# Filler matmuls in the late delta-rule steps of the tensor engine, and an earlier index copy for the final expert scatter

A Trainium2 kernel in raw Bass, reviewed for correctness before it was run.

## The reference

~~~python
import numpy as np
import jax
import jax.numpy as jnp
def _softmax(x, axis=-1):
    return jax.nn.softmax(x, axis=axis)
def _gelu(x):
    return jax.nn.gelu(x, approximate=True)
def _silu(x):
    return jax.nn.silu(x)
def _sigmoid(x):
    return jax.nn.sigmoid(x)
def _layernorm(x, axis=-1, eps=1e-05):
    m = jnp.mean(x, axis=axis, keepdims=True)
    v = jnp.var(x, axis=axis, keepdims=True)
    return (x - m) / jnp.sqrt(v + eps)
def _scatter_add(tgt, idx, src, axis=0):
    return tgt.at[idx].add(src)
def _segment_sum(src, seg, n):
    return jax.ops.segment_sum(src, seg, n)
kernel_name = 'mk_sandwich_d1_jaxref_r4_a33b64'
def setup_inputs(seed: int=0):
    np.random.seed(seed)
    _w = jnp.asarray
    def _L0_attn_setup():
        import jax, jax.numpy as jnp
        import numpy as np
        CHUNK = 64
        L2_EPS = 1e-06
        RMS_EPS = 1e-05
        def _silu(x):
            return x * jax.nn.sigmoid(x)
        def _causal_shared_conv(x, w):
            K = w.shape[0]
            T = x.shape[1]
            xp = jnp.pad(x, ((0, 0), (K - 1, 0), (0, 0)))
            out = w[0] * xp[:, 0:T, :]
            for j in range(1, K):
                out = out + w[j] * xp[:, j:j + T, :]
            return out
        def _l2norm(x):
            return x * jax.lax.rsqrt(jnp.sum(x * x, axis=-1, keepdims=True) + L2_EPS)
        def _delta_rule_chunk(q, k, v, beta, chunk=CHUNK):
            B, H, T, dk = q.shape
            dv = v.shape[-1]
            q = q * dk ** (-0.5)
            nC = T // chunk
            q = q.reshape(B, H, nC, chunk, dk)
            k = k.reshape(B, H, nC, chunk, dk)
            v = v.reshape(B, H, nC, chunk, dv)
            beta = beta.reshape(B, H, nC, chunk)
            k_beta = k * beta[..., None]
            v_beta = v * beta[..., None]
            A = jnp.einsum('bhncd,bhnmd->bhncm', k_beta, k)
            stril = jnp.tril(jnp.ones((chunk, chunk), bool), -1)
            M = jnp.where(stril, A, 0.0) + jnp.eye(chunk, dtype=q.dtype)
            u = jax.scipy.linalg.solve_triangular(M, v_beta, lower=True)
            w = jax.scipy.linalg.solve_triangular(M, k_beta, lower=True)
            tril_incl = jnp.tril(jnp.ones((chunk, chunk), bool))
            def step(S, inp):
                q_i, k_i, u_i, w_i = inp
                u_i = u_i - jnp.einsum('bhcd,bhde->bhce', w_i, S)
                attn = jnp.where(tril_incl, jnp.einsum('bhcd,bhmd->bhcm', q_i, k_i), 0.0)
                o_i = jnp.einsum('bhcd,bhde->bhce', q_i, S) + jnp.einsum('bhcm,bhme->bhce', attn, u_i)
                S = S + jnp.einsum('bhcd,bhce->bhde', k_i, u_i)
                return (S, o_i)
            xs = tuple((jnp.moveaxis(t, 2, 0) for t in (q, k, u, w)))
            S0 = jnp.zeros((B, H, dk, dv), q.dtype)
            _, o = jax.lax.scan(step, S0, xs)
            return jnp.moveaxis(o, 0, 2).reshape(B, H, T, dv)
        key = jax.random.key(seed)
        ks = jax.random.split(key, 10)
        B, T, D, H = (2, 1024, 512, 16)
        sc = 0.02
        return {'x': jax.random.normal(ks[0], (B, T, D), jnp.float32), 'Wq': jax.random.normal(ks[1], (D, D), jnp.float32) * sc, 'Wk': jax.random.normal(ks[2], (D, D), jnp.float32) * sc, 'Wv': jax.random.normal(ks[3], (D, D), jnp.float32) * sc, 'Wb': jax.random.normal(ks[4], (D, H), jnp.float32) * sc, 'Wo': jax.random.normal(ks[5], (D, D), jnp.float32) * sc, 'conv_q': jax.random.normal(ks[6], (4,), jnp.float32) * 0.5, 'conv_k': jax.random.normal(ks[7], (4,), jnp.float32) * 0.5, 'conv_v': jax.random.normal(ks[8], (4,), jnp.float32) * 0.5, 'onorm_w': jnp.ones((D // H,), jnp.float32)}
    _L0_attn_in = _L0_attn_setup()
    def _L0_ffn_setup():
        import math
        import jax, jax.numpy as jnp
        import numpy as np
        from jax import lax
        D = 512
        I = 256
        E = 32
        K = 4
        NG = 8
        TKG = 3
        NSH = 2
        SCALE = 2.5
        CF = 1.25
        B, S = (2, 512)
        def _router(x, router_w, e_bias):
            scores = jax.nn.sigmoid(x @ router_w.T)
            sc = scores + e_bias[None, :]
            T = x.shape[0]
            gs = sc.reshape(T, NG, E // NG)
            group_scores = lax.top_k(gs, 2)[0].sum(-1)
            _, gidx = lax.top_k(group_scores, TKG)
            gmask = jnp.zeros((T, NG), sc.dtype).at[jnp.arange(T)[:, None], gidx].set(1.0)
            smask = jnp.repeat(gmask, E // NG, axis=1)
            masked = jnp.where(smask > 0, sc, 0.0)
            _, topk_idx = lax.top_k(masked, K)
            topk_w = jnp.take_along_axis(scores, topk_idx, axis=1)
            topk_w = topk_w / (topk_w.sum(-1, keepdims=True) + 1e-20)
            topk_w = topk_w * SCALE
            return (topk_idx.astype(jnp.int32), topk_w)
        def _moe_forward(hidden_states, router_w, e_bias, W_gate, W_up, W_down, shared_gate, shared_up, shared_down):
            b, s, d = hidden_states.shape
            T = b * s
            C = int(math.ceil(CF * T / E))
            EC = E * C
            x = hidden_states.reshape(T, d)
            topk_idx, topk_w = _router(x, router_w, e_bias)
            expert_flat = topk_idx.reshape(-1)
            w_flat = topk_w.reshape(-1)
            tok_flat = jnp.repeat(jnp.arange(T, dtype=jnp.int32), K)
            sort_ix = jnp.argsort(expert_flat)
            e_sorted = expert_flat[sort_ix]
            tok_s = tok_flat[sort_ix]
            w_s = w_flat[sort_ix]
            counts = jnp.zeros(E, jnp.int32).at[e_sorted].add(1)
            group_start = jnp.concatenate([jnp.zeros(1, jnp.int32), jnp.cumsum(counts)[:-1].astype(jnp.int32)])
            pos = jnp.arange(T * K, dtype=jnp.int32) - group_start[e_sorted]
            valid = pos < C
            dest = e_sorted * C + jnp.where(valid, pos, 0)
            slots_token = jnp.zeros(EC, jnp.int32).at[dest].add(jnp.where(valid, tok_s, 0))
            slots_w = jnp.zeros(EC, w_s.dtype).at[dest].add(jnp.where(valid, w_s, 0.0))
            Xp = x[slots_token].reshape(E, C, d)
            G = jnp.einsum('ecd,edi->eci', Xp, W_gate)
            U = jnp.einsum('ecd,edi->eci', Xp, W_up)
            Y = jnp.einsum('eci,eid->ecd', jax.nn.silu(G) * U, W_down)
            Yf = Y.reshape(EC, d) * slots_w[:, None]
            out = jnp.zeros((T, d), x.dtype).at[slots_token].add(Yf)
            shared = jax.nn.silu(x @ shared_gate.T) * (x @ shared_up.T) @ shared_down.T
            return (out + shared).reshape(b, s, d)
        key = jax.random.key(seed)
        ks = jax.random.split(key, 8)
        def rn(k, shape, scale=0.02):
            return jax.random.normal(k, shape, jnp.float32) * scale
        return {'hidden_states': jax.random.normal(ks[0], (B, S, D), jnp.float32), 'router_w': rn(ks[1], (E, D)), 'e_bias': jnp.zeros((E,), jnp.float32), 'W_gate': rn(ks[2], (E, D, I)), 'W_up': rn(ks[3], (E, D, I)), 'W_down': rn(ks[4], (E, I, D)), 'shared_gate': rn(ks[5], (I * NSH, D)), 'shared_up': rn(ks[6], (I * NSH, D)), 'shared_down': rn(ks[7], (D, I * NSH))}
    _L0_ffn_in = _L0_ffn_setup()
    _d = {'L0_attn_x': _L0_attn_in['x'], 'L0_attn_Wq': _L0_attn_in['Wq'], 'L0_attn_Wk': _L0_attn_in['Wk'], 'L0_attn_Wv': _L0_attn_in['Wv'], 'L0_attn_Wb': _L0_attn_in['Wb'], 'L0_attn_Wo': _L0_attn_in['Wo'], 'L0_attn_conv_q': _L0_attn_in['conv_q'], 'L0_attn_conv_k': _L0_attn_in['conv_k'], 'L0_attn_conv_v': _L0_attn_in['conv_v'], 'L0_attn_onorm_w': _L0_attn_in['onorm_w'], 'L0_ffn_router_w': _L0_ffn_in['router_w'], 'L0_ffn_e_bias': _L0_ffn_in['e_bias'], 'L0_ffn_W_gate': _L0_ffn_in['W_gate'], 'L0_ffn_W_up': _L0_ffn_in['W_up'], 'L0_ffn_W_down': _L0_ffn_in['W_down'], 'L0_ffn_shared_gate': _L0_ffn_in['shared_gate'], 'L0_ffn_shared_up': _L0_ffn_in['shared_up'], 'L0_ffn_shared_down': _L0_ffn_in['shared_down']}
    _x0 = _d['L0_attn_x']
    _d['L0_attn_x'] = jax.random.normal(jax.random.fold_in(jax.random.key(seed), 1), (2, 1024, 512), dtype=_x0.dtype)
    del _x0
    return _d
def reference(L0_attn_x, L0_attn_Wq, L0_attn_Wk, L0_attn_Wv, L0_attn_Wb, L0_attn_Wo, L0_attn_conv_q, L0_attn_conv_k, L0_attn_conv_v, L0_attn_onorm_w, L0_ffn_router_w, L0_ffn_e_bias, L0_ffn_W_gate, L0_ffn_W_up, L0_ffn_W_down, L0_ffn_shared_gate, L0_ffn_shared_up, L0_ffn_shared_down):
    def _L0_attn_ref(x, Wq, Wk, Wv, Wb, Wo, conv_q, conv_k, conv_v, onorm_w):
        import jax, jax.numpy as jnp
        import numpy as np
        CHUNK = 64
        L2_EPS = 1e-06
        RMS_EPS = 1e-05
        def _silu(x):
            return x * jax.nn.sigmoid(x)
        def _causal_shared_conv(x, w):
            K = w.shape[0]
            T = x.shape[1]
            xp = jnp.pad(x, ((0, 0), (K - 1, 0), (0, 0)))
            out = w[0] * xp[:, 0:T, :]
            for j in range(1, K):
                out = out + w[j] * xp[:, j:j + T, :]
            return out
        def _l2norm(x):
            return x * jax.lax.rsqrt(jnp.sum(x * x, axis=-1, keepdims=True) + L2_EPS)
        def _delta_rule_chunk(q, k, v, beta, chunk=CHUNK):
            B, H, T, dk = q.shape
            dv = v.shape[-1]
            q = q * dk ** (-0.5)
            nC = T // chunk
            q = q.reshape(B, H, nC, chunk, dk)
            k = k.reshape(B, H, nC, chunk, dk)
            v = v.reshape(B, H, nC, chunk, dv)
            beta = beta.reshape(B, H, nC, chunk)
            k_beta = k * beta[..., None]
            v_beta = v * beta[..., None]
            A = jnp.einsum('bhncd,bhnmd->bhncm', k_beta, k)
            stril = jnp.tril(jnp.ones((chunk, chunk), bool), -1)
            M = jnp.where(stril, A, 0.0) + jnp.eye(chunk, dtype=q.dtype)
            u = jax.scipy.linalg.solve_triangular(M, v_beta, lower=True)
            w = jax.scipy.linalg.solve_triangular(M, k_beta, lower=True)
            tril_incl = jnp.tril(jnp.ones((chunk, chunk), bool))
            def step(S, inp):
                q_i, k_i, u_i, w_i = inp
                u_i = u_i - jnp.einsum('bhcd,bhde->bhce', w_i, S)
                attn = jnp.where(tril_incl, jnp.einsum('bhcd,bhmd->bhcm', q_i, k_i), 0.0)
                o_i = jnp.einsum('bhcd,bhde->bhce', q_i, S) + jnp.einsum('bhcm,bhme->bhce', attn, u_i)
                S = S + jnp.einsum('bhcd,bhce->bhde', k_i, u_i)
                return (S, o_i)
            xs = tuple((jnp.moveaxis(t, 2, 0) for t in (q, k, u, w)))
            S0 = jnp.zeros((B, H, dk, dv), q.dtype)
            _, o = jax.lax.scan(step, S0, xs)
            return jnp.moveaxis(o, 0, 2).reshape(B, H, T, dv)
        B, T, D = x.shape
        H = Wb.shape[1]
        dk = Wq.shape[1] // H
        dv = Wv.shape[1] // H
        q = _silu(_causal_shared_conv(x @ Wq, conv_q))
        k = _silu(_causal_shared_conv(x @ Wk, conv_k))
        v = _silu(_causal_shared_conv(x @ Wv, conv_v))
        beta = jax.nn.sigmoid(x @ Wb)
        qh = _l2norm(q.reshape(B, T, H, dk)).transpose(0, 2, 1, 3)
        kh = _l2norm(k.reshape(B, T, H, dk)).transpose(0, 2, 1, 3)
        vh = v.reshape(B, T, H, dv).transpose(0, 2, 1, 3)
        o = _delta_rule_chunk(qh, kh, vh, beta.transpose(0, 2, 1))
        o = o.transpose(0, 2, 1, 3)
        o = o * jax.lax.rsqrt(jnp.mean(o * o, axis=-1, keepdims=True) + RMS_EPS) * onorm_w
        return o.reshape(B, T, H * dv) @ Wo
    def _L0_ffn_ref(hidden_states, router_w, e_bias, W_gate, W_up, W_down, shared_gate, shared_up, shared_down):
        import math
        import jax, jax.numpy as jnp
        import numpy as np
        from jax import lax
        D = 512
        I = 256
        E = 32
        K = 4
        NG = 8
        TKG = 3
        NSH = 2
        SCALE = 2.5
        CF = 1.25
        B, S = (2, 512)
        def _router(x, router_w, e_bias):
            scores = jax.nn.sigmoid(x @ router_w.T)
            sc = scores + e_bias[None, :]
            T = x.shape[0]
            gs = sc.reshape(T, NG, E // NG)
            group_scores = lax.top_k(gs, 2)[0].sum(-1)
            _, gidx = lax.top_k(group_scores, TKG)
            gmask = jnp.zeros((T, NG), sc.dtype).at[jnp.arange(T)[:, None], gidx].set(1.0)
            smask = jnp.repeat(gmask, E // NG, axis=1)
            masked = jnp.where(smask > 0, sc, 0.0)
            _, topk_idx = lax.top_k(masked, K)
            topk_w = jnp.take_along_axis(scores, topk_idx, axis=1)
            topk_w = topk_w / (topk_w.sum(-1, keepdims=True) + 1e-20)
            topk_w = topk_w * SCALE
            return (topk_idx.astype(jnp.int32), topk_w)
        def _moe_forward(hidden_states, router_w, e_bias, W_gate, W_up, W_down, shared_gate, shared_up, shared_down):
            b, s, d = hidden_states.shape
            T = b * s
            C = int(math.ceil(CF * T / E))
            EC = E * C
            x = hidden_states.reshape(T, d)
            topk_idx, topk_w = _router(x, router_w, e_bias)
            expert_flat = topk_idx.reshape(-1)
            w_flat = topk_w.reshape(-1)
            tok_flat = jnp.repeat(jnp.arange(T, dtype=jnp.int32), K)
            sort_ix = jnp.argsort(expert_flat)
            e_sorted = expert_flat[sort_ix]
            tok_s = tok_flat[sort_ix]
            w_s = w_flat[sort_ix]
            counts = jnp.zeros(E, jnp.int32).at[e_sorted].add(1)
            group_start = jnp.concatenate([jnp.zeros(1, jnp.int32), jnp.cumsum(counts)[:-1].astype(jnp.int32)])
            pos = jnp.arange(T * K, dtype=jnp.int32) - group_start[e_sorted]
            valid = pos < C
            dest = e_sorted * C + jnp.where(valid, pos, 0)
            slots_token = jnp.zeros(EC, jnp.int32).at[dest].add(jnp.where(valid, tok_s, 0))
            slots_w = jnp.zeros(EC, w_s.dtype).at[dest].add(jnp.where(valid, w_s, 0.0))
            Xp = x[slots_token].reshape(E, C, d)
            G = jnp.einsum('ecd,edi->eci', Xp, W_gate)
            U = jnp.einsum('ecd,edi->eci', Xp, W_up)
            Y = jnp.einsum('eci,eid->ecd', jax.nn.silu(G) * U, W_down)
            Yf = Y.reshape(EC, d) * slots_w[:, None]
            out = jnp.zeros((T, d), x.dtype).at[slots_token].add(Yf)
            shared = jax.nn.silu(x @ shared_gate.T) * (x @ shared_up.T) @ shared_down.T
            return (out + shared).reshape(b, s, d)
        return _moe_forward(hidden_states, router_w, e_bias, W_gate, W_up, W_down, shared_gate, shared_up, shared_down)
    x = L0_attn_x
    x = x + _layernorm(_L0_attn_ref(_layernorm(x, axis=-1), L0_attn_Wq, L0_attn_Wk, L0_attn_Wv, L0_attn_Wb, L0_attn_Wo, L0_attn_conv_q, L0_attn_conv_k, L0_attn_conv_v, L0_attn_onorm_w), axis=-1)
    x = x + _layernorm(_L0_ffn_ref(_layernorm(x, axis=-1), L0_ffn_router_w, L0_ffn_e_bias, L0_ffn_W_gate, L0_ffn_W_up, L0_ffn_W_down, L0_ffn_shared_gate, L0_ffn_shared_up, L0_ffn_shared_down), axis=-1)
    return x
_drawn_inputs = setup_inputs
def setup_inputs(seed=0):
    import zlib
    import numpy as np
    out = dict(_drawn_inputs(seed))
    spreads = {'L0_attn_onorm_w': (1.0, 0.2), 'L0_ffn_e_bias': (0.0, 0.1)}
    factors = {}
    for name, (base, spread) in spreads.items():
        noise = np.random.default_rng([zlib.crc32(name.encode()), seed]).standard_normal(out[name].shape)
        drawn = base * np.exp(spread * noise) if base else spread * noise
        out[name] = jnp.asarray(drawn.astype(out[name].dtype))
    for name, factor in factors.items():
        out[name] = (out[name] * factor).astype(out[name].dtype)
    return out
~~~

## The kernel before

This version passed the check below.

Parts that the change does not touch are left out, as marked.

~~~python
from contextlib import ExitStack
import concourse.bass as bass
from concourse import mybir
F32 = mybir.dt.float32
BF16 = mybir.dt.bfloat16
I32 = mybir.dt.int32
U32 = mybir.dt.uint32
ALU = mybir.AluOpType
ACT = mybir.ActivationFunctionType
AX_X = mybir.AxisListType.X
P = 128
B, SEQ, D = 2, 1024, 512
H, DK = 16, 32
TT = 128
STEPS = SEQ // TT
KT = D // P
CT = H * DK // P
HT = P // DK
CH = 32
HB = CH // 2
J = TT // CH
COLS = B * TT
I8 = CT * B
G = I8 * J
TAPS = 4
HALO = TAPS - 1
NE, EI = 32, 256
NG, EG = 8, 4
TOPG, TOPK = 3, 4
SCALE = 2.5
NT = B * STEPS
NTOK = B * SEQ
CAP = -(-5 * NTOK // (4 * NE))
FF = 512
FT = FF // P
LN_EPS, L2_EPS, RMS_EPS = 1e-5, 1e-6, 1e-5
SMALL = 1 + HT + 4
RING = 6
PIECES = dict(X=1, H=1, O=1, G=4, P=12, W=8, E=8, F=8, V=4, Y=4)
BANKS = dict(X=2, H=2, O=2, G=4, P=6, W=2, E=2, F=2, V=1, Y=1)
FILL = ["BXRWW", "WWW", "WWW", "PP", "GPP", "GFF", "GFF", "GFF", "FFPP", "HPP", "PP", "VVVV", "YYYY", "PP", "", "EEEEOEEEE"]
FILLS = {0: ["BGGGGXPPPPPPPPPPPP"],
# ... lines 43 to 78 left out
JOBS = all_jobs()
# ... lines 80 to 93 left out
def step_part(nc, ctx, dram, shared):
    def sb(name, shape, dt=F32):
        return ctx.enter_context(nc.sbuf_tensor(name, shape, dt))
    def sem(name):
        return ctx.enter_context(nc.semaphore(name))
    (x, Wq, Wk, Wv, Wb, Wo, conv_q, conv_k, conv_v, onorm_w, router_w, e_bias,
     s_gate, s_up, s_down, x2_d, h_d, acc_d, side_d, beta_d) = dram
    wring, ident, eps_ln, iota_e = shared["wring"], shared["ident"], shared["eps_ln"], shared["iota_e"]
    before, ones, slots_i, spare, tile_1, token = (shared[n] for n in ("before", "ones", "slots_i", "spare", "tile_1", "token"))
    route_m, pick_of, w_part = shared["route_m"], shared["pick_of"], shared["w_part"]
    ffn_w, late = shared["ffn_w"], shared["late"]
    wqkv = wring[:, :].rearrange("p (s k n) -> p s k n", s=3, k=KT)
    wb = sb("wb", [P, KT, H])
    wb_h = sb("wb_h", [P, KT, H])
# ... lines 108 to 123 left out
    shift = sb("shift", [P, 3, B])
    xnT = sb("xnT", [P, KT, COLS])
    pre = sb("pre", [P, 3, I8, HALO + TT])
    cv = sb("cv", [P, 3, I8, TT])
    sig = sb("sig", [P, 3, I8 * TT])
    b16 = sb("b16", [H, COLS])
    beta = sb("beta", [P, CH])
    kqs = [sb(f"kq{n}", [P, G, 2, CH]) for n in range(2)]
# ... lines 132 to 153 left out
    h = sb("h", [P, B, D])
    hT, sh_h = (late[:, n * KT * COLS:(n + 1) * KT * COLS].rearrange("p (k c) -> p k c", k=KT) for n in range(2))
    acc_sb = late[:, 2 * KT * COLS:2 * KT * COLS + B * D].rearrange("p (b d) -> p b d", b=B)
    score = sb("score", [P, STEPS, B, NE])
    ROUTED = 2
    MT = ROUTED * B
# ... lines 160 to 177 left out
    banks = [ctx.enter_context(nc.psum_tensor(f"bank{n}", [P, 512], F32)) for n in range(8)]
# ... lines 179 to 243 left out
    def _(sp):
        sp.dma_start(x_in[:, :, :], x[:, 0:TT, :].rearrange("b p d -> p b d")).then_inc(x_loaded, 16)
        sp.dma_start(wqkv[:, 1, :, :], Wk.rearrange("(k p) n -> p k n", p=P)).then_inc(proj_in[1], 16)
        for n, w in ((1, conv_k), (0, conv_q), (2, conv_v)):
            sp.dma_start(taps[:, n, :], w.rearrange("(o n) -> o n", o=1).to_broadcast([P, TAPS])).then_inc(taps_in, 16)
        for n, w in ((0, Wq), (2, Wv)):
            sp.dma_start(wqkv[:, n, :, :], w.rearrange("(k p) n -> p k n", p=P)).then_inc(proj_in[n], 16)
        sp.dma_start(wb[:, :, :], Wb.rearrange("(k p) n -> p k n", p=P)).then_inc(wb_in, 16)
        small = [(ebias[:, :], e_bias.rearrange("(o n) -> o n", o=1).to_broadcast([P, NE]))]
# ... lines 253 to 307 left out
    def _(pool):
        g = nc.gpsimd
        g.memset(eps_ln[:, :], LN_EPS)
        g.memset(ident[:, :], 0.0).then_inc(first_go, 1)
        pool.wait_ge(first_go, 1)
        g.affine_select(out=ident[:, :], in_=ident[:, :], compare_op=ALU.not_equal, fill=1.0,
                        base=0, pattern=[[-1, P]], channel_multiplier=1).then_inc(first_consts, 1)
        g.memset(headsm[:, :], 0.0)
# ... lines 316 to 319 left out
        g.memset(eps_rms[:, :], RMS_EPS * DK * L2_EPS)
        g.iota(iota_g[:, :], pattern=[[1, NG]], base=0, channel_multiplier=0, allow_small_or_imprecise_dtypes=True)
        g.iota(iota_e[:, :], pattern=[[1, NE]], base=0, channel_multiplier=0, allow_small_or_imprecise_dtypes=True)
        g.memset(before[:, :], 1.0)
        g.memset(ones[:, :], 1.0)
        g.iota(slots_i[:, :], pattern=[[1, CAP]], base=0, channel_multiplier=0, allow_small_or_imprecise_dtypes=True)
        g.iota(spare[:, :], pattern=[[0, 1]], base=NTOK + P, channel_multiplier=1, allow_small_or_imprecise_dtypes=True)
        g.iota(tile_1[:, :], pattern=[[1, NT]], base=1, channel_multiplier=0, allow_small_or_imprecise_dtypes=True)
        g.iota(token[:, :], pattern=[[0, 1]], base=0, channel_multiplier=1, allow_small_or_imprecise_dtypes=True)
        g.memset(acc_sb[:, :, :], 0.0).then_inc(consts_go, 1)
        pool.wait_ge(consts_go, 1)
        made = [1]
        def alone(ins):
            made[0] += 1
            ins.then_inc(consts_go, 1)
            pool.wait_ge(consts_go, made[0])
        for n in range(HT):
            alone(g.memset(headsm[quad(n), quad(n)], 1.0 / DK))
            alone(g.affine_select(out=upto[quad(n), :], in_=upto[quad(n), :], compare_op=ALU.is_ge, fill=0.0,
                                  base=0, pattern=[[1, CH]], channel_multiplier=-1))
        g.affine_select(out=before[:, :], in_=before[:, :], compare_op=ALU.is_gt, fill=0.0,
                        base=0, pattern=[[1, P]], channel_multiplier=-1).then_inc(consts, 1)
        pool.wait_ge(wb_in, 16)
        for kt in range(KT):
            ins = g.tensor_copy(wb_h[:, kt, :].rearrange("p (a c) -> p a c", c=CT), wb[:, kt, :].rearrange("p (c a) -> p a c", c=CT))
        ins.then_inc(heads_ready, 1)
    @block.tensor
    def _(pe):
        te = nc.tensor
        def turn_x(s):
            pe.wait_ge(xn_ready, s + 1)
            for n in range(2):
                ring.wait_free(pe, "X", s, n)
                bank = ring.bank("X", s, n)
                for k in range(2):
                    for b in range(B):
                        kt = 2 * n + k
                        m = te.transpose(bank[:, k * COLS + b * TT:k * COLS + (b + 1) * TT], x_in[:, b, kt * P:(kt + 1) * P], ident[:, :])
                m.then_inc(ring.full("X", s, n), 1)
        def betas(s):
            pe.wait_ge(heads_ready, 1)
            pe.wait_ge(xnT_ready, 2 * (s + 1))
            if s > 1:
                pe.wait_ge(o_out, J * (s - 1))
            for kt in range(KT):
                m = te.matmul(ps_c[1][0:H, COLS:2 * COLS], wb_h[:, kt, :], xnT[:, kt, :], start=(kt == 0), stop=(kt == KT - 1))
            m.then_inc(beta_done, 1)
        def project(s, n, c):
            w, half = (1, 0, 2)[n // 2], n % 2
            if c == 0:
                pe.wait_ge(xnT_ready, 2 * (s + 1))
                pe.wait_ge(proj_in[w], 16)
                ring.wait_free(pe, "P", s, n)
            bank = ring.bank("P", s, n)
            ct = 2 * half + c
            for kt in range(KT):
                m = te.matmul(bank[:, c * COLS:(c + 1) * COLS], wqkv[:, w, kt, ct * P:(ct + 1) * P], xnT[:, kt, :],
                              start=(kt == 0), stop=(kt == KT - 1))
            if c == 1:
                m.then_inc(ring.full("P", s, n), 1)
        def gram(s, j):
            kq = kqs[s % 2]
            pe.wait_ge(kq_ready, 2 * (s + 1))
            ring.wait_free(pe, "G", s, j)
            bank = ring.bank("G", s, j)
            for i in range(I8):
                for hh in range(HT):
                    m = te.matmul(bank[quad(hh), i * 64:(i + 1) * 64], kq[quad(hh), i * J + j, 0, :], kq[quad(hh), i * J + j, :, :].rearrange("p a c -> p (a c)"),
                                  start=True, stop=True)
            m.then_inc(ring.full("G", s, j), 1)
        def core(s, fill):
            kq, gram_q = kqs[s % 2], 1 + s % 2
            for j in range(J):
                now, here, aside = state[j % 2], ps_c[j % 2], ps_c[(j + 1) % 2]
                if j == 0:
                    pe.wait_ge(kq_ready, 2 * (s + 1))
                if J * s + j > 0:
                    pe.wait_ge(state_ready, J * s + j)
                for i in range(I8):
                    for hh in range(HT):
                        m = te.matmul(here[quad(hh), i * 64:(i + 1) * 64], now[quad(hh), i, :], kq[quad(hh), i * J + j, :, :].rearrange("p a c -> p (a c)"),
                                      start=(i == 0), stop=False, skip_group_check=True)
                m.then_inc(ks_done, 1)
                fill(4 * j)
                if j == 0:
                    pe.wait_ge(beta_ready, min(s + 2, STEPS))
                    if s >= 2:
                        pe.wait_ge(score_ready, s - 1)
                    pe.wait_ge(inv_ready, s + 1)
                if J * s + j > 0:
                    pe.wait_ge(o_out, J * s + j)
                pe.wait_ge(resid_ready, J * s + j + 1)
                for i in range(I8):
                    for hh in range(HT):
                        m = te.matmul(aside[quad(hh), i * DK:(i + 1) * DK], invT[quad(hh), i * J + j, :], resid[quad(hh), i, :], start=True, stop=True)
                m.then_inc(solved, 1)
                fill(4 * j + 1)
                pe.wait_ge(unew_ready, J * s + j + 1)
                if J * s + j < J * STEPS - 1:
                    for i in range(I8):
                        for hh in range(HT):
                            m = te.matmul(aside[quad(hh), i * DK:(i + 1) * DK], k_tok[quad(hh), i * J + j, :], unew[quad(hh), i, :], start=True, stop=True)
                    m.then_inc(ds_done, 1)
                fill(4 * j + 2)
                for i in range(I8):
                    for hh in range(HT):
                        m = te.matmul(here[quad(hh), i * 64 + DK:(i + 1) * 64], unew[quad(hh), i, :], grams[quad(hh), gram_q, i * J + j, :],
                                      start=False, stop=(i == I8 - 1), skip_group_check=True)
                m.then_inc(o_done, 1)
                fill(4 * j + 3)
        def stay_awake(count):
            for n in range(count):
                te.matmul(ps_c[0][:, :], ident[:, :], wo[:, n % CT, :], start=True, stop=True)
        def output_squares(s):
            pe.wait_ge(sums_ready, s + 1)
            for half in range(2):
                ring.wait_free(pe, "O", s, half)
                bank = ring.bank("O", s, half)
                for c in range(2):
                    cols = slice((2 * half + c) * COLS, (2 * half + c + 1) * COLS)
                    m = te.matmul(bank[:, c * COLS:(c + 1) * COLS], headsm[:, :], o_r[:, cols], start=True, stop=True)
                m.then_inc(ring.full("O", s, half), 1)
        def out_proj(s, b, ct):
            if ct == 0:
                pe.wait_ge(on_ready, s + 1)
                pe.wait_ge(wo_scaled, 1)
                ring.wait_free(pe, "W", s, b)
            bank = ring.bank("W", s, b)
            m = te.matmul(bank[:, :], o_ch[:, ct * B + b, :], wo[:, ct, :], start=(ct == 0), stop=(ct == CT - 1))
            if ct == CT - 1:
                m.then_inc(ring.full("W", s, b), 1)
        def turn_h(s):
            if s == STEPS - 1:
                stay_awake(4)
            pe.wait_ge(h_ready, s + 1)
            for n in range(2):
                ring.wait_free(pe, "H", s, n)
                bank = ring.bank("H", s, n)
                for k in range(2):
                    for b in range(B):
                        kt = 2 * n + k
                        m = te.transpose(bank[:, k * COLS + b * TT:k * COLS + (b + 1) * TT], h[:, b, kt * P:(kt + 1) * P], ident[:, :])
                m.then_inc(ring.full("H", s, n), 1)
        def router(s):
            pe.wait_ge(small_in, 16 * SMALL)
            pe.wait_ge(hT_ready, 2 * (s + 1))
            pe.wait_ge(beta_ready, min(s + 4, STEPS))
            pe.wait_ge(o_out, J * min(s + 2, STEPS))
            for b in range(B):
                for kt in range(KT):
                    m = te.matmul(ps_c[1][:, b * P:(b + 1) * P], hT[:, kt, b * TT:(b + 1) * TT], wr[:, kt, :], start=(kt == 0), stop=(kt == KT - 1))
            m.then_inc(score_done, 1)
        def shared_up(s, section, a, q):
            half, w = "EF".index(section), (sg_w, su_w)[a]
            if q == 0:
                pe.wait_ge(weights_in, 16 * 4)
                pe.wait_ge(hT_ready, 2 * (s + 1))
                ring.wait_free(pe, section, s, a)
            bank = ring.bank(section, s, a)
            c = q // 2
            ft = 2 * half + c
            for kt in range(2 * (q % 2), 2 * (q % 2) + 2):
                m = te.matmul(bank[:, c * COLS:(c + 1) * COLS], w[:, kt, ft * P:(ft + 1) * P], hT[:, kt, :], start=(kt == 0), stop=(kt == KT - 1))
            if q == 3:
                m.then_inc(ring.full(section, s, a), 1)
        def shared_down(s, section, ft):
            b = "VY".index(section)
            if ft == 0:
                pe.wait_ge(hid_ready, s + 1)
                ring.wait_free(pe, section, s, 0)
            bank = ring.bank(section, s, 0)
            m = te.matmul(bank[:, :], sh_h[:, ft, b * TT:(b + 1) * TT], sd_w[:, ft, :], start=(ft == 0), stop=(ft == FT - 1))
            if ft == FT - 1:
                m.then_inc(ring.full(section, s, 0), 1)
# ... lines 494 to 530 left out
    def _(act):
        sc_e = nc.scalar
        class Steps:
            count = 0
        def link(ins):
            Steps.count += 1
            ins.then_inc(act_step, 1)
            act.wait_ge(act_step, Steps.count)
        def end_steps():
            act.sem_clear(act_step)
            Steps.count = 0
        def rstd(n, s):
            act.wait_ge(stats_ready[n], s + 1)
# ... lines 544 to 557 left out
        def take_beta(s):
            act.wait_ge(beta_done, s + 1)
            if s > 0:
                act.wait_ge(beta_out, 16 * s)
            link(sc_e.activation(b16[:, :], ps_c[1][0:H, COLS:2 * COLS], ACT.Exp, scale=-1.0))
            link(sc_e.activation(b16[:, :], b16[:, :], ACT.Ln, bias=1.0))
            sc_e.activation(b16[:, :], b16[:, :], ACT.Exp, scale=-1.0).then_inc(beta_ready, 1)
        def take_projection(s, n):
            a, half = n // 2, n % 2
            w = (1, 0, 2)[a]
            if s > 0 and half == 0:
                act.wait_ge(halo_done, 3 * (s - 1) + a + 1)
                if w == 2:
# ... lines 571 to 577 left out
            release("P", s, n)
            if s == 0 and half == 0:
                act.sem_inc(pre_half, 1)
            if half == 1:
# ... lines 582 to 677 left out
        def body(s):
# ... lines 679 to 725 left out
            take_new(core, 3)
            if old >= 0 and s < STEPS:
                take_shared(old, 1)
            if nxt:
# ... lines 730 to 732 left out
            if s == STEPS:
                take_shared(old, 1)
            if last >= 0 and s < STEPS:
                gate_factor(last, 0)
            output_norm(core)
# ... lines 738 to 754 left out
    def _(dve):
        v = nc.vector
        class Steps:
            count = 0
        def link(ins):
            Steps.count += 1
            ins.then_inc(dve_step, 1)
            dve.wait_ge(dve_step, Steps.count)
        def end_steps():
            dve.sem_clear(dve_step)
            Steps.count = 0
        def flat(ap):
            return ap.rearrange("p i t -> p (i t)")
# ... lines 768 to 910 left out
        def rows_residual(s):
# ... lines 912 to 914 left out
            moments(2, s, [x2[:, b, :] for b in range(B)])
        def one_hot(dst, index, iota, n, m, count, width):
            t = hot[:, 0:m * count * width].rearrange("p (m k e) -> p m k e", m=m, k=count)
            link(v.tensor_tensor(t, iota[:, :].rearrange("p (a b e) -> p a b e", a=1, b=1).to_broadcast([P, m, count, width]),
                                 index[:, 0:m, n, 0:count].rearrange("p m (k o) -> p m k o", o=1).to_broadcast([P, m, count, width]), ALU.is_equal))
            link(v.tensor_reduce(dst[:, 0:m, :], t.rearrange("p m k e -> p m e k"), AX_X, ALU.add))
        def route_scores(s, n=1):
# ... lines 922 to 1004 left out
        def body(s):
# ... lines 1006 to 1079 left out
            if new:
                second_times(0)
            if last >= 0 and s < STEPS:
                hidden_gate(last, 0)
            if new:
                second_times(1)
            scale_output(core)
            if s == STEPS:
                hidden_gate(last, 0)
                route_scores(4, 2)
                route_groups(4, 2)
            if last >= 0 and s < STEPS:
                hidden_up(last, 0)
            if new:
# ... lines 1094 to 1116 left out
def expert_part(nc, ctx, dram, shared):
    def sb(name, shape, dt=F32):
        return ctx.enter_context(nc.sbuf_tensor(name, shape, dt))
    def sem(name):
        return ctx.enter_context(nc.semaphore(name))
    W_gate, W_up, W_down, x2_d, h_d, acc_d, side_d, out = dram
    wring, ident, eps, iota_e = shared["wring"], shared["ident"], shared["eps_ln"], shared["iota_e"]
    before, ones, slots_i, spare, tile_1, token = (shared[n] for n in ("before", "ones", "slots_i", "spare", "tile_1", "token"))
    route_m, pick_of, w_part = shared["route_m"], shared["pick_of"], shared["w_part"]
    ffn_w, late = shared["ffn_w"], shared["late"]
    FACTS = 5
    QT = NT // 4
    SLOTS = 8
    TURNS_E = NE // SLOTS
    XG = 8
    FIRST = 4
    ZQ = 4
    ZR = STEPS // ZQ
# ... lines 1135 to 1138 left out
    EARLY = (0, 1, 2, 6, 7)
    sg_w, su_w, sd_w = (ffn_w[:, n * KT * FF:(n + 1) * KT * FF].rearrange("p (k n) -> p k n", k=KT) for n in range(3))
    hT, sh_h = (late[:, n * KT * COLS:(n + 1) * KT * COLS].rearrange("p (k c) -> p k c", k=KT) for n in range(2))
    acc_sb = late[:, 2 * KT * COLS:2 * KT * COLS + B * D].rearrange("p (b d) -> p b d", b=B)
    hid_f = sh_h[:, 2:4, :]
    w_gate = [w[:, 0:1024].rearrange("p (k i) -> p k i", k=KT) for w in slots]
# ... lines 1145 to 1153 left out
    tmp_f = sb("tmp_f", [P, NE])
    row_i = sb("row_i", [P, NE], I32)
    slot_w = sb("slot_w", [P, NE])
    gidx = [sb(f"gidx{q}", [P, 1], I32) for q in range(XG)]
    sidx = [sb(f"sidx{q}", [P, 1], I32) for q in range(4)]
    xg = [sb(f"xg{q}", [P, D]) for q in range(4)]
    xg += [chosen[:, 4 * q:4 * q + 4, :, :].rearrange("p t k e -> p (t k e)") for q in range(4)]
# ... lines 1161 to 1170 left out
    ps_x = [ctx.enter_context(nc.psum_tensor(f"ps_x{q}", [P, 512], F32)) for q in range(2)]
    ps_g = [ctx.enter_context(nc.psum_tensor(f"ps_g{q}", [P, 512], F32)) for q in range(2)]
    ps_y = [ctx.enter_context(nc.psum_tensor(f"ps_y{q}", [P, 512], F32)) for q in range(2)]
    ps_p = ctx.enter_context(nc.psum_tensor("ps_p", [P, 512], F32))
    ps_t = ctx.enter_context(nc.psum_tensor("ps_t", [P, 512], F32))
# ... lines 1176 to 1187 left out
    rows_ready = sem("rows_ready")
    w_in = [sem(f"w_in{q}") for q in range(SLOTS)]
    gidx_ready = sem("gidx_ready")
    gathered = [sem(f"gathered{q}") for q in range(XG)]
# ... lines 1192 to 1198 left out
    ys_ready = sem("ys_ready")
    sidx_ready = sem("sidx_ready")
    added = sem("added")
    added_side = sem("added_side")
# ... lines 1203 to 1221 left out
    def over_experts(eng, step, done=0):
        for q in range(done, SLOTS):
            step(q, q)
        with eng.Fori(1, TURNS_E - 1) as r:
            for q in range(SLOTS):
                step(SLOTS * r + q, q)
        for q in range(SLOTS):
            step(NE - SLOTS + q, q)
    def since(eng, semaphore, e, count, each=1):
        if not (isinstance(e, int) and count <= 0):
            eng.wait_ge(semaphore, each * count)
    def to_side(e, q):
        return q % 2 == 1
    def wait_added(eng, e, q):
        if to_side(e, q):
            eng.wait_ge(added_side, 16 * (e // 2 + 1) if isinstance(e, int) else 8 * (e - q) + 16 * (q // 2 + 1))
        else:
            eng.wait_ge(added, 16 * (e // 2 + 1) if isinstance(e, int) else 8 * (e - q) + 16 * (q // 2 + 1))
    @block.sync
    def _(sp):
        def load(e, q):
            since(sp, y_done, e, e - SLOTS + 1)
            sp.dma_start(w_gate[q], W_gate.rearrange("e (p k) i -> e p k i", k=KT)[e]).then_inc(w_in[q], 16)
            sp.dma_start(w_up[q], W_up.rearrange("e (p k) i -> e p k i", k=KT)[e]).then_inc(w_in[q], 16)
            sp.dma_start(w_down[q], W_down.rearrange("e (k p) d -> e p k d", p=P)[e]).then_inc(w_in[q], 16)
            if isinstance(e, int) and e >= NE - SLOTS:
                sp.dma_start(r_all[:, 2 * q:2 * q + 2, :], x2_d.rearrange("(p t) d -> p t d", p=P)[:, 2 * q:2 * q + 2, :]).then_inc(r_in, 16)
        for q in EARLY:
            load(q, q)
        for n in range(FIRST):
            sp.wait_ge(gathered[n], 16)
        sp.wait_ge(ffn_out, B)
        sp.dma_start(acc_d[0:NTOK, :].rearrange("(b t p) d -> t p b d", p=TT, b=B)[STEPS - 1], acc_sb[:, :, :]).then_inc(ffn_stored, 16)
        sp.wait_ge(ffn_down, B)
        load(4, 4)
        sp.wait_ge(ffn_stored, 16)
        load(3, 3)
        load(5, 5)
        over_experts(sp, load, SLOTS)
        sp.wait_ge(y_done, NE)
        wait_added(sp, NE - 2, SLOTS - 2)
        for n in range(2):
            sp.dma_start(other_in[n], acc_t[n]).then_inc(acc_in[n], 16)
        wait_added(sp, NE - 1, SLOTS - 1)
        for n in range(STEPS):
            sp.dma_start(tile_in[n], side_t[n]).then_inc(side_in[n], 16)
            if n + 2 < STEPS:
                sp.dma_start(other_in[n + 2], acc_t[n + 2]).then_inc(acc_in[n + 2], 16)
        for n in range(STEPS):
            sp.wait_ge(z_first, n + 1)
            sp.dma_start(out_t[n], tile_in[n]).then_inc(z_out, 16)
        sp.wait_ge(z_out, 16 * STEPS)
    @block.gpsimd
    def _(pool):
        g = nc.gpsimd
        for q in range(2):
            ins = g.memset(xgT[q][:, :, :], 0.0)
        ins.then_inc(padded, 1)
        def gather(e, q):
            since(pool, turned, e, e - XG + 1)
            g.tensor_copy(gidx[q % XG][0:CAP, :], row_i[0:CAP, bass.ds(e, 1)]).then_inc(gidx_ready, 1)
            pool.wait_ge(gidx_ready, e + 1)
            pool.sem_inc(pool_passed, 1)
            g.indirect_dma_start(out=xg[q % XG][0:CAP, :], out_offset=None, in_=h_d[:, :],
                                 in_offset=bass.IndirectOffsetOnAxis(ap=gidx[q % XG][0:CAP, 0:1], axis=0)).then_inc(gathered[q % XG], 16)
        def scatter(e, q):
            g.tensor_copy(sidx[q % 4][0:CAP, :], row_i[0:CAP, bass.ds(e, 1)]).then_inc(sidx_ready, 1)
            pool.wait_ge(sidx_ready, e + 1)
            pool.wait_ge(ys_ready, e + 1)
            if isinstance(e, int) and e == 0:
                pool.wait_ge(ffn_stored, 16)
            rows = side_d if to_side(e, q) else acc_d
            done = added_side if to_side(e, q) else added
            if not (isinstance(e, int) and e < 2):
                wait_added(pool, e - 2, (q - 2) % SLOTS)
            pool.sem_inc(pool_passed, 1)
            g.indirect_dma_start(out=rows[:, :], out_offset=bass.IndirectOffsetOnAxis(ap=sidx[q % 4][0:CAP, 0:1], axis=0),
                                 in_=ys[q % 4][0:CAP, :], in_offset=None, compute_op=ALU.add).then_inc(done, 16)
        AHEAD = 5
        def step(e, q):
            gather(e, q)
            if not (isinstance(e, int) and e < AHEAD):
                scatter(e - AHEAD, (q - AHEAD) % SLOTS)
        pool.wait_ge(rows_ready, 1)
        over_experts(pool, step)
        for e in range(NE - AHEAD, NE):
            scatter(e, e % SLOTS)
        for n in range(STEPS):
            pool.wait_ge(side_in[n], 16)
            pool.wait_ge(acc_in[n], 16)
            g.tensor_tensor(tile_in[n], tile_in[n], other_in[n], ALU.add).then_inc(z_in, 1)
    @block.tensor
    def _(pe):
        te = nc.tensor
        masks = route_m[:, :, :, :].rearrange("p b t e -> p (b t e)")
        te.matmul(ps_p[:, :], before[:, :], masks, start=True, stop=False, skip_group_check=True)
        for n in range(1, NT):
            m = te.matmul(ps_p[:, n * NE:], ones[:, :], masks[:, 0:(NT - n) * NE], start=False, stop=(n == NT - 1), skip_group_check=True)
        m.then_inc(counted, 1)
        def shared_up(a):
            w = (sg_w, su_w)[a]
            for c in range(2):
                for kt in range(KT):
                    m = te.matmul(ps_x[a][:, c * COLS:(c + 1) * COLS], w[:, kt, (2 + c) * P:(3 + c) * P], hT[:, kt, :], start=(kt == 0), stop=(kt == KT - 1))
            m.then_inc(ffn_up, 1)
        def shared_down(b):
            pe.wait_ge(ffn_hid, 1)
            for ft in range(FT):
                m = te.matmul(ps_y[b][:, :], sh_h[:, ft, b * TT:(b + 1) * TT], sd_w[:, ft, :], start=(ft == 0), stop=(ft == FT - 1))
            m.then_inc(ffn_down, 1)
        for a in range(2):
            shared_up(a)
        for n in range(1):
            te.matmul(ps_g[0][:, :], ident[:, :], sd_w[:, n, :], start=True, stop=True)
        pe.wait_ge(facts_ready, 1)
        pe.wait_ge(token_facts, 1)
        for t in range(NT):
            if t % QT == 0:
                pe.wait_ge(slots_ready, t // QT + 1)
            for k in range(TOPK):
                m = te.matmul(ps_t[0:CAP, 0:FACTS * NE], at_slot[:, t, k, :], fact[:, t, k, :, :].rearrange("p f e -> p (f e)"),
                              start=(t == 0 and k == 0), stop=(t == NT - 1 and k == TOPK - 1))
        m.then_inc(table_done, 1)
        for b in range(B):
            shared_down(b)
        def turn(e, q):
            x = xg[q % XG][0:CAP, :].rearrange("c (p k) -> c k p", k=KT)
            pe.wait_ge(gathered[q % XG], 16 * (e // XG + 1) if isinstance(e, int) else 2 * (e - q) + 16)
            since(pe, xgT_ready, e, e - 1)
            for k in range(KT):
                m = te.transpose(ps_x[q % 2][:, k * P:k * P + CAP], x[:, k, :], ident[0:CAP, 0:CAP])
            m.then_inc(turned, 1)
        def gate_up(e, q):
            pe.wait_ge(w_in[q], 48 * (e // SLOTS + 1) if isinstance(e, int) else 6 * (e - q) + 48)
            pe.wait_ge(xgT_ready, e + 1)
            since(pe, hid_ready, e, e - 1)
            for a, w in enumerate((w_gate[q], w_up[q])):
                for i in range(2):
                    for k in range(KT):
                        m = te.matmul(ps_g[q % 2][:, (2 * a + i) * P:(2 * a + i + 1) * P], w[:, k, i * P:(i + 1) * P], xgT[q % 2][:, k, :],
                                      start=(k == 0), stop=(k == KT - 1))
            m.then_inc(gu_done, 1)
        def down(e, q):
            pe.wait_ge(hid_ready, e + 1)
            since(pe, ys_ready, e, e - 1)
            for i in range(2):
                m = te.matmul(ps_y[q % 2][0:CAP, :], hid[q % 2][:, i, :], w_down[q][:, i, :], start=(i == 0), stop=(i == 1))
            m.then_inc(y_done, 1)
        def step(e, q):
            turn(e, q)
            if not (isinstance(e, int) and e < 2):
                down(e - 2, (q - 2) % SLOTS)
            gate_up(e, q)
        pe.wait_ge(ffn_out, B)
        over_experts(pe, step)
        down(NE - 2, SLOTS - 2)
        down(NE - 1, SLOTS - 1)
    @block.scalar
    def _(act):
# ... lines 1381 to 1394 left out
        def step(e, q):
            rows(e, q)
            if not (isinstance(e, int) and e < 1):
                gate(e - 1, (q - 1) % SLOTS)
        sc_e.preload_act_table_set("natural_log_exp_and_others")
        sc_e.activation(fact[:, :, :, 4, :], pick_of[:, :, :, :], ACT.Copy, scale=token[:, 0:1])
# ... lines 1401 to 1414 left out
        over_experts(act, step)
        gate(NE - 1, SLOTS - 1)
        def z_inverse(r, q):
            act.wait_ge(z_stats, ZQ * r + q + 1)
# ... lines 1419 to 1433 left out
    def _(dve):
        v = nc.vector
        class Steps:
            count = 0
        def link(ins):
            Steps.count += 1
            ins.then_inc(dve_chain, 1)
            dve.wait_ge(dve_chain, Steps.count)
        def end_steps():
            dve.sem_clear(dve_chain)
            Steps.count = 0
        def over_picks(ap):
            return ap.rearrange("p t (o e) -> p t o e", o=1).to_broadcast([P, NT, TOPK, NE])
# ... lines 1447 to 1472 left out
        link(v.scalar_tensor_tensor(out=row_f[0:CAP, :], in0=tmp_f[0:CAP, :], scalar=spare[0:CAP, 0:1], in1=row_f[0:CAP, :], op0=ALU.mult, op1=ALU.add))
        v.tensor_scalar(row_i[0:CAP, :], row_f[0:CAP, :], float(-P), None, ALU.add).then_inc(rows_ready, 1)
        link(v.tensor_tensor(slot_w[0:CAP, :], t_[:, 1, :], t_[:, 2, :], ALU.add))
        link(v.tensor_tensor(slot_w[0:CAP, :], slot_w[0:CAP, :], t_[:, 0, :], ALU.add))
# ... lines 1477 to 1484 left out
        def weigh(e, q):
            dve.wait_ge(y_done, e + 1)
            if not (isinstance(e, int) and e < 4):
                wait_added(dve, e - 4, (q - 4) % SLOTS)
            v.tensor_scalar(ys[q % 4][0:CAP, :], ps_y[q % 2][0:CAP, :], slot_w[0:CAP, bass.ds(e, 1)], None, ALU.mult).then_inc(ys_ready, 1)
        def step(e, q):
            if not (isinstance(e, int) and e < 1):
                gate(e - 1, (q - 1) % SLOTS)
            if not (isinstance(e, int) and e < 2):
                weigh(e - 2, (q - 2) % SLOTS)
        over_experts(dve, step)
        gate(NE - 1, SLOTS - 1)
        weigh(NE - 2, SLOTS - 2)
        weigh(NE - 1, SLOTS - 1)
        def z_moments(r, q):
            n = ZQ * r + q
# ... lines 1501 to 1510 left out
        def z_add(r, q):
            n = ZQ * r + q
            dve.wait_ge(z_norm, n + 1)
            dve.wait_ge(r_in, 16 * SLOTS)
            v.tensor_tensor(tile_in[n], tile_in[n], r_all[:, 2 * n:2 * n + 2, :], ALU.add).then_inc(z_first, 1)
        for n in range(STEPS + 3):
# ... lines 1517 to 1522 left out
def delta_moe_layer(nc, x, Wq, Wk, Wv, Wb, Wo, conv_q, conv_k, conv_v, onorm_w, router_w, e_bias,
                    W_gate, W_up, W_down, s_gate, s_up, s_down, out):
    x2_d = nc.dram_tensor("x2_rows", [NTOK, D], F32, kind="Internal").ap()
    h_d = nc.dram_tensor("h_rows", [NTOK + CAP, D], F32, kind="Internal").ap()
    beta_d = nc.dram_tensor("beta_rows", [H, COLS], F32, kind="Internal").ap()
    acc_d = nc.dram_tensor("moe_rows", [NTOK + CAP, D], F32, kind="Internal").ap()
    side_d = nc.dram_tensor("side_rows", [NTOK + CAP, D], F32, kind="Internal").ap()
    with ExitStack() as both:
        def sb(name, shape, dt=F32):
            return both.enter_context(nc.sbuf_tensor(name, shape, dt))
        shared = dict(
# ... lines 1534 to 1538 left out
            late=sb("late", [P, 3 * 1024]),
            ident=sb("ident", [P, P]),
            eps_ln=sb("eps_ln", [P, 1]),
            iota_e=sb("iota_e", [P, NE]),
# ... lines 1543 to 1553 left out
_INS = ["attn_x", "attn_Wq", "attn_Wk", "attn_Wv", "attn_Wb", "attn_Wo", "attn_conv_q", "attn_conv_k", "attn_conv_v",
        "attn_onorm_w", "ffn_router_w", "ffn_e_bias", "ffn_W_gate", "ffn_W_up", "ffn_W_down",
        "ffn_shared_gate", "ffn_shared_up", "ffn_shared_down"]
_TURNED = {"ffn_router_w", "ffn_shared_gate", "ffn_shared_up", "ffn_shared_down"}
def kernel(**inputs):
# ... lines 1559 to 1564 left out
    for name in _INS:
# ... lines 1566 to 1568 left out
        args.append(nc.dram_tensor(f"in_{name}", a.shape, _mybir.dt.from_np(a.dtype), kind="ExternalInput").ap())
    out = nc.dram_tensor("out_0", (B, SEQ, D), _mybir.dt.from_np(_np.dtype("float32")), kind="ExternalOutput").ap()
# ... lines 1571 to 1574 left out
~~~

## The change

The change keeps the tensor engine's clock up in the second-to-last delta-rule step, where no projection work is left to fill the gaps. It issues dummy identity matmuls into PSUM space that is free and about to be overwritten: the next gram bank, the next shared-down bank, and the unused half of the side bank. In the expert phase, the GpSimd row-index copy for the last scatter moves ahead of the previous scatter's waits. The tail of the scatter chain is shortened by one copy and its semaphore round trip.

~~~diff
--- before.py
+++ after.py
@@ -378,8 +378,11 @@
             if c == 1:
                 m.then_inc(ring.full("P", s, n), 1)
         def gram(s, j):
             kq = kqs[s % 2]
+            if s == STEPS - 1 and j == 0:
+                ring.wait_free(pe, "G", s, j)
+                stay_awake_in(ring.bank("G", s, j), 5)
             pe.wait_ge(kq_ready, 2 * (s + 1))
             ring.wait_free(pe, "G", s, j)
             bank = ring.bank("G", s, j)
             for i in range(I8):
@@ -392,8 +395,11 @@
             for j in range(J):
                 now, here, aside = state[j % 2], ps_c[j % 2], ps_c[(j + 1) % 2]
                 if j == 0:
                     pe.wait_ge(kq_ready, 2 * (s + 1))
+                if s == STEPS - 2 and j == J - 1:
+                    ring.wait_free(pe, "Y", STEPS - 4, 0)
+                    stay_awake_in(ring.bank("Y", STEPS - 4, 0), 10)
                 if J * s + j > 0:
                     pe.wait_ge(state_ready, J * s + j)
                 for i in range(I8):
                     for hh in range(HT):
@@ -407,8 +413,10 @@
                         pe.wait_ge(score_ready, s - 1)
                     pe.wait_ge(inv_ready, s + 1)
                 if J * s + j > 0:
                     pe.wait_ge(o_out, J * s + j)
+                if s == STEPS - 2 and j == 2:
+                    stay_awake_in(aside, 3)
                 pe.wait_ge(resid_ready, J * s + j + 1)
                 for i in range(I8):
                     for hh in range(HT):
                         m = te.matmul(aside[quad(hh), i * DK:(i + 1) * DK], invT[quad(hh), i * J + j, :], resid[quad(hh), i, :], start=True, stop=True)
@@ -426,8 +434,11 @@
                         m = te.matmul(here[quad(hh), i * 64 + DK:(i + 1) * 64], unew[quad(hh), i, :], grams[quad(hh), gram_q, i * J + j, :],
                                       start=False, stop=(i == I8 - 1), skip_group_check=True)
                 m.then_inc(o_done, 1)
                 fill(4 * j + 3)
+        def stay_awake_in(bank, count):
+            for n in range(count):
+                te.matmul(bank[:, COLS:2 * COLS], ident[:, :], wqkv[:, 0, n % KT, 0:COLS], start=True, stop=True, skip_group_check=True)
         def stay_awake(count):
             for n in range(count):
                 te.matmul(ps_c[0][:, :], ident[:, :], wo[:, n % CT, :], start=True, stop=True)
         def output_squares(s):
@@ -1283,10 +1294,15 @@
             pool.wait_ge(gidx_ready, e + 1)
             pool.sem_inc(pool_passed, 1)
             g.indirect_dma_start(out=xg[q % XG][0:CAP, :], out_offset=None, in_=h_d[:, :],
                                  in_offset=bass.IndirectOffsetOnAxis(ap=gidx[q % XG][0:CAP, 0:1], axis=0)).then_inc(gathered[q % XG], 16)
+        def scatter_rows(e, q):
+            g.tensor_copy(sidx[q % 4][0:CAP, :], row_i[0:CAP, bass.ds(e, 1)]).then_inc(sidx_ready, 1)
         def scatter(e, q):
-            g.tensor_copy(sidx[q % 4][0:CAP, :], row_i[0:CAP, bass.ds(e, 1)]).then_inc(sidx_ready, 1)
+            if not (isinstance(e, int) and e == NE - 1):
+                scatter_rows(e, q)
+            if isinstance(e, int) and e == NE - 2:
+                scatter_rows(NE - 1, SLOTS - 1)
             pool.wait_ge(sidx_ready, e + 1)
             pool.wait_ge(ys_ready, e + 1)
             if isinstance(e, int) and e == 0:
                 pool.wait_ge(ffn_stored, 16)
~~~

## The check

The check is the build for the chip, then a run in the instruction-level simulator with its race detector on. The run must end, and the outputs must be finite and agree with the reference within bounds. The ways it can end:

A. it passes
B. a data race: two accesses to the same memory (SBUF, PSUM or DRAM) that nothing orders, a PSUM bank conflict among them
C. a semaphore race: a wait that different increments can meet, or an increment or clear that is not ordered with a wait and can change what the wait sees
D. deadlock or hang: instructions wait on each other for ever, whether the build finds the cycle, the simulator stops, or the run times out
E. NaN or inf turns up in an output or on the way
F. wrong values: finite, but they differ from the reference by more than the check allows
G. a read of memory that was never written or still holds another tile's data, or an access out of bounds
H. the build refuses the kernel: no space, an operand or instruction that the hardware rules do not allow, or a check of the builder such as low-precision accumulation
I. the chip stops the program with an error

## The review, before the run

**Filler operands.** `stay_awake_in` multiplies `ident` by `wqkv[:, 0, n % KT, 0:COLS]` into `bank[:, COLS:2*COLS]`, a [128, 256] fp32 output inside one bank, the same shape as `project`. PE already waited on `proj_in[w]` in `project`, so Wq has landed. `wring` is next written by the expert part's `EARLY` loads. That part opens with matmuls on `route_m` and `hT` without a wait, so the two blocks must be separated by a barrier. A hidden reuse of `wring` inside the step part would be a race; nothing shown does that.

**Gram bank.** `gram(STEPS - 1, 0)` calls `ring.wait_free`, issues five fillers, then performs the old waits. Only the order of two waits changes, with no PE signal between them, so no new cycle arises. The real grams write all 512 columns with `start=True`. `wait_free` takes its job by name, so a second call should only repeat the wait.

**Side bank, s = 6, j = 2.** Here `aside` is `ps_c[1]`.
- It last served as `here` for j = 1. `o_out >= 26` means that chunk's output was evacuated; its other columns were consumed before `resid_ready` for j = 1, already waited.
- `betas` also uses columns 256:512 of this bank. The j = 0 wait `beta_ready >= min(s+2, STEPS)` = 8 covers the last of them.
- `score_ready >= 5` closes the router's use.
- The Trainium skill's PSUM page says a starting matmul clears written bits over the whole bank in the quadrants it touches. No group is open in `ps_c[1]`; the open accumulation is in `ps_c[0]`. At j = 3 the `start=(i == 0)` matmul clears each quadrant again.
- Other engines read `ps_c[0]` for the residual at that moment, a different bank.

**Shared-down bank, s = 6, j = 3.** This place deserves the least trust, because the ring and any special fill list for this step are not shown.
- With the default list, `YYYY` is slot 12, directly after this chunk's first matmuls. `take_shared(old, 1)` agrees that Y belongs to step s - 2 = STEPS - 4.
- If a special list placed Y before slot 12, the filler would overwrite live results.
- The wait now stands before the ks matmuls, so the previous tenant's release must not need `ks_done` of j = 3. Without X and P, the order is W0 W1 G0 G1 F0 G2 G3 F1 H0 H1 V Y.
- Six places back from Y is G2. In ordinary steps P3 at slot 9 already needs G2's bank, before ks of j = 3. Its release therefore cannot depend on that ks, and no cycle forms.
- Afterwards `shared_down` rewrites the full bank from `ft == 0`.

**Last scatter index.** `scatter(30)` now writes `sidx[2]` and then `sidx[3]`. The previous user of `sidx[3]` is the scatter of expert 27. `scatter(29)` ran `wait_added(pool, e - 2, ...)` for expert 27: `added_side >= 16 * 14 = 224`. The odd experts 1 to 27 supply exactly 224 before 29 is issued. That DMA has therefore finished before the early copy.

**Counts.** `sidx_ready` still gets 32 increments from one engine in program order. `scatter(30)` waits for 31 and `scatter(31)` for 32. The higher increment comes from the later Pool instruction, so reaching 31 proves copy 30 is done. `pool_passed`, `ys_ready` and `added` counts are unchanged. Inside the `Fori`, e is not an int and the copy runs as before. The main loop's last unrolled turn reaches only `scatter(26)`; 27 to 31 come from the tail loop, each once.

**Scope, bounds and numerics.** `stay_awake_in` is a closure defined before the engine body calls it. No index leaves its tensor. Filler results are finite and never read.

Chances: A 0.80, B 0.07, C 0.02, D 0.05, E 0.005, F 0.025, G 0.01, H 0.015, I 0.005.

Forecast: A

## The result

The version passed the check.

## An earlier try

An earlier version of this change failed with a data race:

~~~text
PsumBankConflict: PSUM bank conflict (core 0): DVE READ(bank7) and the earlier PE WRITE(bank7) both use PSUM bank 7, partitions 0-31, and nothing orders them: the earlier instruction is PE instruction #5334 and engine DVE is only synchronized with PE instructions through #5288. Two engines may not access one 2048-byte PSUM bank within the same 32-partition quadrant at the same time, reads included and whether or not their bytes overlap (here partitions 0-127 on PE and 0-127 on DVE): the bank is one single-ported RAM per partition and the hardware does not arbitrate. On trn2 the NEFF runs to completion and NRT reports TRAINIUM_NC_ERROR_TYPE_PSUM_COLLISION (NRT_EXEC_COMPLETED_WITH_ERR, code 1004), a colliding read can return corrupted data and a colliding Activation or DVE write is mostly dropped; measured for every pairing of a PE write, an Activation read or write and a DVE read or write in one block, clean across quadrants and across banks. Order the two with a semaphore wait, or put them on different banks. (neuron-cc's scheduler fences such pairs, in a pass concourse does not run; Tile serializes the accesses to each PSUM bank.)
[cut]
~~~

From that version to this one:

~~~diff
--- before.py
+++ after.py
@@ -391,19 +391,20 @@
                                   start=True, stop=True)
             m.then_inc(ring.full("G", s, j), 1)
         def core(s, fill):
             kq, gram_q = kqs[s % 2], 1 + s % 2
             for j in range(J):
                 now, here, aside = state[j % 2], ps_c[j % 2], ps_c[(j + 1) % 2]
                 if j == 0:
                     pe.wait_ge(kq_ready, 2 * (s + 1))
                 if s == STEPS - 2 and j == J - 1:
-                    stay_awake_in(here, 10)
+                    ring.wait_free(pe, "Y", STEPS - 4, 0)
+                    stay_awake_in(ring.bank("Y", STEPS - 4, 0), 10)
                 if J * s + j > 0:
                     pe.wait_ge(state_ready, J * s + j)
                 for i in range(I8):
                     for hh in range(HT):
                         m = te.matmul(here[quad(hh), i * 64:(i + 1) * 64], now[quad(hh), i, :], kq[quad(hh), i * J + j, :, :].rearrange("p a c -> p (a c)"),
                                       start=(i == 0), stop=False, skip_group_check=True)
                 m.then_inc(ks_done, 1)
                 fill(4 * j)
                 if j == 0:
~~~

## Which parts matter

Each of these was run through the same check:

- the change without its part at lines 382 to 382 (from `pe.wait_ge(kq_ready, 2 * (s + 1))`) of the kernel before: passed the check
- the change without its part at lines 1287 to 1288 (from `def scatter(e, q):`) of the kernel before: passed the check

## Why

The version holds because each filler burst goes into a bank that no other engine is still reading when PE reaches it. The earlier try shows that this, not column overlap, is the condition that counts.

**The earlier try.** At `s == STEPS - 2 and j == J - 1` it ran `stay_awake_in(here, 10)` above the `state_ready` wait.
- For j = 3, `here` is `ps_c[1]`. For j = 2, `aside` was `ps_c[(2 + 1) % 2]`, the same bank.
- PE puts the state update of j = 2 there (`k_tok` times `unew`, then `ds_done`). In the code shown, PE first learns that the update has been taken from `pe.wait_ge(state_ready, J * s + j)`, here 27.
- The fillers stood before that wait, so they could write while the update was still being read. The tool reported a DVE read of bank 7 against an earlier PE write.
- The update occupies columns 0 to 255 (8 × 32) and the filler 256 to 511. The message says that overlap of bytes does not matter.
- That bank 7 is `ps_c[1]`, and that the DVE read is the state update, is inferred. The one changed call and the order of the waits support it.

**Late fillers now.** The burst keeps its early place but uses the Y ring bank, behind `ring.wait_free(pe, "Y", STEPS - 4, 0)`. That is the wait `shared_down` uses before it takes the bank. In the visible fill list `YYYY` is slot 12, after the first matmuls of j = 3, so no result is in the bank yet. `shared_down` then rewrites all 512 columns from `ft == 0`. A special fill list that put Y earlier could have let the fillers destroy a result (not run).

**Side bank, j = 2.** Here `aside` is `ps_c[1]` again, but the burst stands below its waits.
- `state_ready >= 25`, waited at j = 1, closes the read of the j = 0 update.
- `resid_ready >= 26`, also waited at j = 1, closes the residual read of that chunk.
- `o_out >= 26` closes the read of the j = 1 output.
- `beta_ready` and `score_ready`, waited at j = 0, close the `betas` and router uses.
- Placed above the `o_out` wait, the burst could meet the evacuation of j = 1 (not run).

**Written bits.** The Trainium skill's PSUM page says a starting matmul clears the bits of the whole bank in the quadrants it touches. When the j = 2 burst runs, the open group is in `ps_c[0]` (`here`), so a burst in `ps_c[1]` clears nothing in use. The gram and Y banks hold no open group when their bursts run.

**Gram bank.** The burst follows `ring.wait_free(pe, "G", s, j)`, and the grams rewrite every column with `start=True`. Without this part the check also passes.

**Scatter indices.** The early copy for expert 31 writes `sidx[3]`, last used by expert 27. `scatter(29)` waited for `added_side` to reach 16 × 14 = 224, so that DMA is over. With two index buffers the copy would have overwritten expert 29's indices before any wait on its DMA (not run). Without this part the check also passes.

**Not settled.** The ring's code and any special fill list for this step are not shown. The j = 2 burst and the Y burst were not removed one at a time.

## On a chip

The pass does not show that the fillers keep the array's clock up or shorten the kernel, which is their apparent purpose; the Trainium skill's page on TensorE describes the clock as depending on recent activity, in a free-running window. That page also calls its per-event trace data unreliable, so the gain would have to be measured as time on a chip, and nothing shown does so.

## The review in hindsight

The forecast was right. The deciding step was treating the late burst as the place of least trust and closing it with the ring: "Afterwards `shared_down` rewrites the full bank from `ft == 0`", together with slot 12 of the fill list and the count back to G2. The earlier try failed at exactly this call, with another bank.

A read was left implicit. For the side bank at j = 2, the review closed the j = 1 output and residual, the `betas` columns and the router. It did not name the state update of j = 0, which PE also wrote into `ps_c[1]` and which another engine must read. That read is closed by `pe.wait_ge(state_ready, J * s + j)` at j = 1, with the value 25. It is the kind of read that appears to have raced in the earlier try. The j = 1 matmuls into `ps_c[1]` already stand below that wait, so the review's conclusion was right without naming it.

The scatter analysis, with 224 increments before the early copy, was worked out fully, and the run without that part does not contradict it.

## What to carry to other kernels

When dummy matmuls are added to fill a gap, list every engine that still reads or writes the target bank at that point or has a result in it yet to read, and find the wait above the dummies that closes each access. Check also that no accumulation group is open in that bank. Disjoint columns do not help, because the conflict is by bank and 32-partition quadrant. With two banks that swap roles each trip, look at what the bank was used for in the previous trip. A wait just below the insertion point may be the one that made the bank safe.
